# A change to a kernel

A Trainium2 kernel in raw Bass. Each change is traced through the code before it is run; then its result is given, and at the end why.

## The inputs

From the reference program:

~~~python
kernel_name = 'mk_seq_postln_d1_jaxref_r4_79ec0b'
_drawn_inputs = setup_inputs
def setup_inputs(seed: int=0):
    np.random.seed(seed)
    _w = jnp.asarray
    def _L0_attn_setup():
        import jax, jax.numpy as jnp
        import numpy as np
        H = 16
        DK = 128
        DV = 128
        M = 64
        EPS = 1e-05
        CLAMP = 32.0
        ROPE_BASE = 10000.0
        def _rope(x, cos, sin):
            x1, x2 = jnp.split(x, 2, axis=-1)
            return jnp.concatenate([x1 * cos - x2 * sin, x2 * cos + x1 * sin], axis=-1)
        key = jax.random.key(seed)
        ks = jax.random.split(key, 9)
        B, T, D = (1, 512, 512)
        sc = 0.02
        return {'hidden_states': jax.random.normal(ks[0], (B, T, D), jnp.float32), 'Wq': jax.random.normal(ks[1], (H * DK, D), jnp.float32) * sc, 'Wk': jax.random.normal(ks[2], (H * DK, D), jnp.float32) * sc, 'Wv': jax.random.normal(ks[3], (H * DV, D), jnp.float32) * sc, 'Wg': jax.random.normal(ks[4], (H * DV, D), jnp.float32) * sc, 'Wo': jax.random.normal(ks[5], (D, H * DV), jnp.float32) * sc, 'Ws1': jax.random.normal(ks[6], (16, D), jnp.float32) * sc, 'Ws2': jax.random.normal(ks[7], (H * M, 16), jnp.float32) * sc, 'bs2': jnp.zeros((H * M,), jnp.float32), 'g_norm_weight': jnp.ones((DV,), jnp.float32)}
    _L0_attn_in = _L0_attn_setup()
    def _L0_ffn_setup():
        import jax, jax.numpy as jnp
        import numpy as np
        key = jax.random.key(seed)
        k1, k2, k3, k4 = jax.random.split(key, 4)
        B, S, D_IN, D_OUT = (4, 1024, 512, 512)
        x = jax.random.normal(k1, (B, S, D_IN), dtype=jnp.float32)
        weight = jax.random.normal(k2, (D_OUT, D_IN), dtype=jnp.float32) * 0.02
        scale_weight = jax.random.uniform(k3, (D_OUT,), dtype=jnp.float32, minval=0.5, maxval=1.5)
        bias = jax.random.normal(k4, (D_OUT,), dtype=jnp.float32) * 0.02
        return {'x': x, 'weight': weight, 'scale_weight': scale_weight, 'bias': bias}
    _L0_ffn_in = _L0_ffn_setup()
    _d = {'L0_attn_hidden_states': _L0_attn_in['hidden_states'], 'L0_attn_Wq': _L0_attn_in['Wq'], 'L0_attn_Wk': _L0_attn_in['Wk'], 'L0_attn_Wv': _L0_attn_in['Wv'], 'L0_attn_Wg': _L0_attn_in['Wg'], 'L0_attn_Wo': _L0_attn_in['Wo'], 'L0_attn_Ws1': _L0_attn_in['Ws1'], 'L0_attn_Ws2': _L0_attn_in['Ws2'], 'L0_attn_bs2': _L0_attn_in['bs2'], 'L0_attn_g_norm_weight': _L0_attn_in['g_norm_weight'], 'L0_ffn_weight': _L0_ffn_in['weight'], 'L0_ffn_scale_weight': _L0_ffn_in['scale_weight'], 'L0_ffn_bias': _L0_ffn_in['bias']}
    _x0 = _d['L0_attn_hidden_states']
    _d['L0_attn_hidden_states'] = jax.random.normal(jax.random.fold_in(jax.random.key(seed), 1), (4, 512, 512), dtype=_x0.dtype)
    del _x0
    return _d
def setup_inputs(seed=0):
    import zlib
    import numpy as np
    out = dict(_drawn_inputs(seed))
    spreads = {'L0_attn_bs2': (0.0, 0.8), 'L0_attn_g_norm_weight': (1.0, 0.2)}
    factors = {'L0_attn_Wq': 8.0,
     'L0_attn_Wk': 8.0,
     'L0_attn_Ws1': 8.0,
     'L0_attn_Ws2': 8.0,
     'L0_ffn_bias': 3.39}
    for name, (base, spread) in spreads.items():
        noise = np.random.default_rng([zlib.crc32(name.encode()), seed]).standard_normal(out[name].shape)
        drawn = base * np.exp(spread * noise) if base else spread * noise
        out[name] = jnp.asarray(drawn.astype(out[name].dtype))
    for name, factor in factors.items():
        out[name] = (out[name] * factor).astype(out[name].dtype)
    return out
~~~

## The kernel

This version passes the check below. Parts that the changes do not touch are left out, as marked.

~~~python
from contextlib import ExitStack
import concourse.bass as bass
from concourse import mybir
P = 128
BATCH, T, D = 4, 512, 512
HEADS, DK, DV, M = 16, 128, 128, 64
RANK = 16
HG = 4
GROUPS = HEADS // HG
CB = T // P
CHUNKS = BATCH * CB
STEPS = GROUPS * CHUNKS
KT = D // P
F = HG * DK
H = HG * M
CLAMP, EPS = 32.0, 1e-5
SCALE = DK ** -0.5
WQ, WK, WV, WG, WO = range(5)
# ... lines 19 to 30 left out
def gated_slot_attention_block(nc, hs_cols, hs_rows, w_groups, ws1, small_in, ffn_w, ffn_scale, ffn_bias, out):
    with ExitStack() as ctx:
        def sb(name, cols, dt=F32):
            return ctx.enter_context(nc.sbuf_tensor(name, [P, cols], dt))
        def bank(name):
            return ctx.enter_context(nc.psum_tensor(name, [P, 512], F32))
        def sem(name):
            return ctx.enter_context(nc.semaphore(name))
        x_dram = nc.dram_tensor("x_scratch", (1 + CHUNKS + STEPS, P, D), F32, kind="Internal").ap()
        s_dram = nc.dram_tensor("s_scratch", (P, H), F32, kind="Internal").ap()
        o_dram, k_dram = [nc.dram_tensor(n, (P, F), F32, kind="Internal").ap() for n in ("o_scratch", "k_scratch")]
        w_hi = [sb(f"w_hi{m}", KT * F, F32R) for m in range(4)]
        w_lo = [sb(f"w_lo{m}", KT * F, F32R) for m in range(4)]
        wo_hi, wo_lo = sb("wo_hi", HG * D, F32R), sb("wo_lo", HG * D, F32R)
        w_raw = [sb(f"w_raw{s}", KT * F) for s in range(2)]
        ws2_part = sb("ws2_part", HEADS * M, F32R)
        wf_hi, wf_lo = w_hi[WQ], w_lo[WQ]
        small = sb("small_ops", TABLE_COLS)
        cos_t, sin_t, keep, ident, gn, one_row, u_of_own, u_of_hi, w_of_own, w_of_hi = [
            small[:, a:b] for a, b in SMALL.values() if b <= TABLE_COLS]
        o_turning = sb("o_turning", 2 * F)
        o_blocks, oT_raw = o_turning[:, 0:F], o_turning[:, F:2 * F]
        ws2_raw = o_turning[:, :]
        ones = sb("ones", P)
        minus_half = sb("minus_half", HG)
        ws1_raw = sb("ws1_raw", KT * 64)
        ws1_split = sb("ws1_split", KT * P, F32R)
        u_rounded, u_scaled = sb("u_rounded", 2 * P, F32R), sb("u_scaled", 2 * P)
        u_all = sb("u_all", CHUNKS * P, F32R)
        masked, w2_and_sq = [sb(n, F)[:, :] for n in ("masked", "w2_and_sq")]
        gate = [sb(f"gate{s}", F)[:, :] for s in range(2)]
        kv = [sb(f"kv{s}", 2 * F)[:, :] for s in range(2)]
        prob, okT, s_clip = [sb(n, H)[:, :] for n in ("prob", "okT", "s_clip")]
        es = [sb(f"es{s}", H)[:, :] for s in range(2)]
        hs_raw = [sb(f"hs_raw{s}", KT * P) for s in range(2)]
        scale_row = hs_raw[0]
        hs_hi = [sb(f"hs_hi{s}", KT * 2 * P, F32R) for s in range(2)]
        hs_lo = [sb(f"hs_lo{s}", KT * 2 * P, F32R) for s in range(2)]
        qT, kT = [[sb(f"{n}{s}", HG * 2 * P) for s in range(2)] for n in ("qT", "kT")]
        k_blocks = sb("k_blocks", F)
        rope_a, rope_b = sb("rope_a", F), sb("rope_b", F)
        esT = [sb(f"esT{s}", 2 * H) for s in range(2)]
        enzT = sb("enzT", H)
        cumsT = [sb(f"cumsT{s}", H) for s in range(2)]
        ok_max, p_sum, sum_sq = sb("ok_max", HG), sb("p_sum", HG), sb("sum_sq", HG)
        eps_sum, var, rms = sb("eps_sum", HG), sb("var", HG), sb("rms", HG)
        pT, states, s1 = sb("pT", H), sb("states", 2 * H), sb("s1", H)
        o_gated = sb("o_gated", F)
        oT = sb("oT", 2 * F, F32R)
        oT_hi, oT_lo = oT[:, 0:F], oT[:, F:2 * F]
        last_oT_hi, last_oT_lo = u_all[:, 0:F], u_all[:, F:2 * F]
        ws2_low = oT
        part = [sb(f"part{s}", D) for s in range(2)]
        bank_qv, bank_kg, bank_t, bank_a, bank_c, bank_e = [
            bank(n) for n in ("bank_qv", "bank_kg", "bank_t", "bank_a", "bank_c", "bank_e")]
        s1_acc = bank_e[:, 0:H]
        bank_wo = ctx.enter_context(nc.psum_tensor("bank_wo", [P, 1024], F32))
        bank_s, bank_o = bank_wo[:, 0:512], bank_wo[:, 512:1024]
        slots_acc = okT_acc = bank_wo[:, H:2 * H]
        ok_acc = bank_wo[:, 512:512 + H]
        u_acc = bank_wo[:, 512:512 + 2 * P]
        def w2_of(h):
            start = 512 * (h % 2) + P * (h // 2)
            return bank_wo[:, start:start + P]
        def o_of(h):
            start = 512 * (h % 2) + H + P * (h // 2)
            return bank_wo[:, start:start + P]
        def okT_of(h):
            rows, at = slice(64 * (h % 2), 64 * (h % 2) + 64), H + P * (h // 2)
            return bank_wo[rows, at:at + P]
        def paired(bank_half):
            return bank_wo[:, :].rearrange("p (e k r x) -> p e k r x", e=2, k=2, x=P)[:, :, bank_half, :, :]
        def by_parity(ap):
            return ap.rearrange("p (r e x) -> p e r x", e=2, x=P)
        LAST = 4
        bias_row = rope_b
        def quarters(t):
            return [t[:, D * s:D * s + D] for s in range(LAST)]
        x_row, x1, x1T_hi, x1T_lo = [quarters(t) for t in (w_raw[1], w_raw[0], w_hi[2], w_lo[2])]
        x1_bias, y_row, z = [[t[:, :] for t in four] for four in (
            (qT[0][:, 0:D], kv[0][:, 0:D], kv[1][:, 0:D], qT[0][:, D:2 * D]), (kT[0][:, 0:D], kv[0][:, D:2 * D], kv[1][:, D:2 * D], w2_and_sq), (gate[0], gate[1], masked, rope_a))]
        banks_T, banks_ffn = (bank_c, bank_e, bank_a, bank_s), (bank_qv, bank_kg, bank_t, bank_o)
        def bank_g(n):
            return bank_qv if n == 2 else bank_kg
        FIRST, SECOND = 0, 1
        STATS, MEAN_VAR, VAR_EPS, NEG_MEAN, RSTD, SHIFT, ROWS = range(7)
        norms = []
# ... lines 118 to 123 stand in the diff
        first_hs_in = sem("first_hs_in")
        first_hi_made, first_lo_made = sem("first_hi_made"), sem("first_lo_made")
        stored = [sem(f"stored{s}") for s in range(2)]
        hs_in = [sem(f"hs_in{s}") for s in range(2)]
        w_in = [sem(f"w_in{s}") for s in range(2)]
        halves_set, ones_set, ws2_made = sem("halves_set"), sem("ones_set"), sem("ws2_made")
        u_mm, u_hi_made, u_made = sem("u_mm"), sem("u_hi_made"), sem("u_made")
        ws1_hi_made, ws1_lo_made = sem("ws1_hi_made"), sem("ws1_lo_made")
        hs_hi_made, hs_lo_made = sem("hs_hi_made"), sem("hs_lo_made")
        w_hi_made, wq_lo_made, wk_lo_made, wv_lo_made, wg_lo_made, wo_hi_made, wo_lo_made = [
            sem(n) for n in ("w_hi_made", "wq_lo_made", "wk_lo_made", "wv_lo_made", "wg_lo_made", "wo_hi_made",
                             "wo_lo_made")]
        q_mm, k_mm, v_mm, g_mm, s_mm, out_mm = [sem(n) for n in ("q_mm", "k_mm", "v_mm", "g_mm", "s_mm", "out_mm")]
        a_mm, okT_mm, w2_mm, o_mm, states_mm, sT_mm = [
            sem(n) for n in ("a_mm", "okT_mm", "w2_mm", "o_mm", "states_mm", "sT_mm")]
        enzT_made = sem("enzT_made")
        s_blocks_made, s_blocks_out, s1_in = [sem(n) for n in ("s_blocks_made", "s_blocks_out", "s1_in")]
        pT_mm, ok_mm, oT_mm, s1_mm = [sem(n) for n in ("pT_mm", "ok_mm", "oT_mm", "s1_mm")]
        s1_made, k_states_made = sem("s1_made"), sem("k_states_made")
        q_turned, q_summed, k_turned, k_summed = [sem(n) for n in ("q_turned", "q_summed", "k_turned", "k_summed")]
        v_made, states_made, a_masked, w2_masked = [
            sem(n) for n in ("v_made", "states_made", "a_masked", "w2_masked")]
        th_made, gate_made, s_clipped, es_made, sT_clipped, esT_made, cumsT_made = [
            sem(n) for n in ("th_made", "gate_made", "s_clipped", "es_made", "sT_clipped", "esT_made", "cumsT_made")]
        o_blocks_made, o_blocks_out, oT_in = [sem(n) for n in ("o_blocks_made", "o_blocks_out", "oT_in")]
        k_blocks_made, k_blocks_out, k_in = [sem(n) for n in ("k_blocks_made", "k_blocks_out", "k_in")]
        ok_scaled, ok_maxed, ok_shifted, prob_made, prob_summed, pT_made = [
            sem(n) for n in ("ok_scaled", "ok_maxed", "ok_shifted", "prob_made", "prob_summed", "pT_made")]
        o_squared, sq_summed, eps_scaled, var_made, rms_made, o_gated_made, o_norm_made = [
            sem(n) for n in ("o_squared", "sq_summed", "eps_scaled", "var_made", "rms_made", "o_gated_made",
                             "o_norm_made")]
        oT_hi_made, oT_lo_made, part_made = sem("oT_hi_made"), sem("oT_lo_made"), sem("part_made")
        bias_in, wf_scaled_made, wf_hi_made, wf_lo_made = [
            sem(n) for n in ("bias_in", "wf_scaled_made", "wf_hi_made", "wf_lo_made")]
        x_in = [sem(f"x_in{s}") for s in range(LAST)]
        z_out = [sem(f"z_out{s}") for s in range(LAST)]
        norm_sems = [[sem(f"{name}_{what}_made") for what in
                      ("stats", "mean_var", "var_eps", "neg_mean", "rstd", "shift", "rows")]
                     for name in ("first", "second")]
        biased_made, x1T_mm, x1T_hi_made, x1T_lo_made, ffn_mm, y_made = [
            sem(n) for n in ("biased_made", "x1T_mm", "x1T_hi_made", "x1T_lo_made", "ffn_mm", "y_made")]
        LOOP_STORES = [STEPS // 2, STEPS // 2]
# ... lines 166 to 226 left out
        def has_low_rank(i):
            return i % 2 == 1 and i + 3 <= CHUNKS
# ... lines 229 to 242 left out
        def last_phase(eng, lag_max, tick, begin=LAST, before=LAST, after={}):
            for t in range(begin, before):
                tick(t, t % LAST)
                if t in after:
                    after[t]()
            with eng.Fori(before // LAST, CHUNKS // LAST) as r:
                for s in range(LAST):
                    tick(r * LAST + s, s)
            for t in range(CHUNKS, CHUNKS + lag_max):
                tick(t, t % LAST)
        def staged(t, s, lag):
            return t - lag, (s - lag) % LAST, not isinstance(t, int) or 0 <= t - lag < CHUNKS
# ... lines 255 to 258 left out
        def _(sp):
# ... lines 260 to 292 left out
            def row_free(j):
                sp.wait_ge(norm_sems[FIRST][ROWS], j + (1 - LAST))
            def store_part(j):
                sp.wait_ge(part_made, j)
                sp.dma_start(x_dram[j + CHUNKS], part[j % 2][:, :]).then_inc(stored[j % 2], 16)
# ... lines 298 to 330 left out
            def step(u, g, b, c, last, left):
# ... lines 332 to 335 left out
                if left == 1:
                    sp.wait_ge(wf_hi_made, 1)
                    sp.wait_ge(wf_lo_made, 1)
                    for j in range(LAST):
# ... lines 340 to 344 left out
                if i + 4 <= STEPS:
                    sp.wait_ge(hs_hi_made, i + 2)
                    sp.wait_ge(hs_lo_made, i + 2)
                    load_hs(c % 2, (i + 3) % CHUNKS)
                if c == 0 and last:
                    load_w(WQ, g + 1)
                    load_w(WK, g + 1)
                if i > 2:
                    store_part(i - 2)
                if i == 1:
                    store_k(1)
                    load_k(1, 0)
                if c == 2 and last:
                    sp.wait_ge(wq_lo_made, g + 1)
                    load_w(WV, g + 1)
                if i > 1:
                    store_o(i - 1)
                if i > 1:
                    load_o(i - 1)
                if c == 2 and last:
                    sp.wait_ge(wk_lo_made, g + 1)
                    load_w(WG, g + 1)
                if i > 2:
                    sp.wait_ge(stored[i % 2], parts_of(i - 2) * 16)
                load_x(i % 2, hs_rows[i - 1] if i <= CHUNKS else x_dram[i])
                if c == 3 and last:
                    sp.wait_ge(wg_lo_made, g + 1)
                    load_w(WO, g + 1)
                s_here, k_last = has_state(c) and not s1_on_pe(i), k_after_p(b, c, last)
                if s_here:
                    store_s(carried(u, c) - 1)
                if k_last:
                    load_s(carried(u, c) - 1)
                if left and c != CB - 2:
                    store_k(state_no(i + 1))
                if s_here and not k_last:
                    load_s(carried(u, c) - 1)
                if left and c != CB - 2:
                    load_k(state_no(i + 1), (c + 1) % 2)
            all_steps_in_line(step)
            for j in range(LAST, 2 * LAST):
                row_free(j)
                load_row(j, j % LAST)
            store_part(STEPS - 1)
            store_part(STEPS)
            for s in range(2):
                sp.wait_ge(stored[s], 16 * LOOP_STORES[s])
            with sp.Fori(2, CHUNKS // LAST) as r:
# ... lines 393 to 400 stand in the diff
            pool.memset(ones[:, :], 1.0).then_inc(ones_set, 1)
            def hs_split(j):
                raw = hs_first if j == 1 else hs_raw[(j - 1) % 2]
                pool.wait_ge(hs_hi_made, j)
                pool.tensor_tensor(in_pair(hs_lo, j), tiles_of(raw[:, :]),
                                   in_pair(hs_hi, j).bitcast(F32), ALU.subtract).then_inc(hs_lo_made, 1)
            def q_sum(n, parts=ropes):
                pair, half = half_of(n)
                pool.wait_ge(q_turned, n)
                pool.tensor_tensor(qT[pair % 2][:, F * half:F * half + F], parts[0], parts[1], ALU.add
                                   ).then_inc(q_summed, 1)
            def k_sum(n, parts=ropes):
                pair, half = half_of(n)
                pool.wait_ge(k_turned, n)
                pool.tensor_tensor(kT[pair % 2][:, F * half:F * half + F], parts[0], parts[1], ALU.add
                                   ).then_inc(k_summed, 1)
            def low_part(m, n, made, sums):
                pool.wait_ge(cumsT_made, 2 * sums)
                pool.wait_ge(w_hi_made, n)
                for k in range(KT):
                    cols = slice(F * k, F * k + F)
                    piece = pool.tensor_tensor(w_lo[m][:, cols], w_raw[SLOT[m]][:, cols], w_hi[m][:, cols].bitcast(F32),
                                               ALU.subtract)
                piece.then_inc(made, 1)
            def scale_ffn(sums):
                pool.wait_ge(cumsT_made, 2 * sums)
                pool.wait_ge(w_in[1], 16 * FFN_RAW_IN)
                pool.wait_ge(scale_in, 16)
                for k in range(KT):
                    cols = slice(D * k, D * k + D)
                    pool.tensor_tensor(w_raw[1][:, cols], w_raw[1][:, cols], scale_row[:, :], ALU.mult
                                       ).then_inc(wf_scaled_made, 1)
            def split_ffn(sums):
                pool.wait_ge(cumsT_made, 2 * sums)
                pool.wait_ge(wf_hi_made, 1)
                for k in range(KT):
                    cols = slice(D * k, D * k + D)
                    piece = pool.tensor_tensor(wf_lo[:, cols], w_raw[1][:, cols], wf_hi[:, cols].bitcast(F32), ALU.subtract)
                piece.then_inc(wf_lo_made, 1)
            hs_split(1)
            hs_split(2)
            q_sum(1)
            q_sum(2, second_ropes)
# ... lines 444 to 448 left out
            def tick(t, s):
                j, slot, there = staged(t, s, 2)
                if there:
                    pool.wait_ge(norm_sems[FIRST][ROWS], j + 1)
                    pool.tensor_tensor(x1_bias[slot], x1[slot], bias_row[:, :], ALU.add).then_inc(biased_made, 1)
                for which, lag in ((FIRST, 0), (SECOND, 4)):
                    j, slot, there = staged(t, s, lag)
                    if there:
                        var_eps, rstd = norms[which][VAR_EPS][slot], norms[which][RSTD][slot]
                        pool.wait_ge(norm_sems[which][VAR_EPS], j + 1)
                        pool.tensor_tensor(rstd[:, :], var_eps[:, :], minus_half[:, 0:1], ALU.pow
                                           ).then_inc(norm_sems[which][RSTD], 1)
            def o_norm(j):
# ... lines 462 to 465 left out
                pool.tensor_tensor(per_head(o_gated[:, :]), per_head(o_gated[:, :]), over_columns(rms[:, :], DV),
                                   ALU.mult).then_inc(o_norm_made, 1)
# ... lines 468 to 499 left out
        def _(act):
            def copy(dst, src, scale=1.0):
                return act.activation(dst, src, ACT.Copy, scale=scale)
            def u_hi(n, chunks=1):
# ... lines 504 to 506 left out
                cols = slice(0, P * chunks)
                act.activation(u_rounded[:, cols], u_acc[:, cols], ACT.Identity, bias=one_row
                               ).then_inc(u_hi_made, chunks)
                copy(u_scaled[:, cols], u_acc[:, cols], u_of_own).then_inc(u_hi_made, chunks)
# ... lines 511 to 536 left out
                act.wait_ge(wait, n)
                copy(dst, src).then_inc(made, 1)
            act.dma_start(first_raw[WQ][0], w_groups[0, WQ][:, first_cols(0)]).then_inc(first_in[WQ][0], 16)
            act.wait_ge(halves_set, 1)
            copy(sum_sq[:, :], minus_half[:, :])
            first_hs_split()
            hs_split(2)
            first_hi(WQ)
            first_hi(WK)
            act.wait_ge(const_in, 16)
            u_hi(2, 2)
            act.wait_ge(ws1_in, 16)
            copy(ws1_of(0), ws1_tiles()).then_inc(ws1_hi_made, 1)
            first_hi(WV)
            act.wait_ge(ws2_in, 16)
            ws2_hi(0, H)
            first_hi(WG)
            hs_split(3)
            from_bank(all_v(0), per_block(bank_qv[:, :]), v_mm, 1, v_made)
            hs_split(4)
            exp_s(0, 1)
            act.wait_ge(g_mm, 1)
            act.activation(gate[0][:, :], bank_kg[:, :], ACT.Tanh, scale=0.5).then_inc(th_made, 1)
            exp_sT(0)
            from_bank(all_v(1), per_block(bank_c[:, :]), v_mm, 2, v_made)
            ws2_hi(H, GROUPS * H)
            def rows(which, j, slot, src, dst):
                neg_mean, rstd, shift = [norms[which][k][slot] for k in (NEG_MEAN, RSTD, SHIFT)]
                act.wait_ge(norm_sems[which][RSTD], j + 1)
                act.activation(shift[:, :], neg_mean[:, :], ACT.Copy, scale=rstd[:, 0:1]
                               ).then_inc(norm_sems[which][SHIFT], 1)
                act.wait_ge(norm_sems[which][SHIFT], j + 1)
                act.activation(dst, src, ACT.Identity, bias=shift[:, 0:1], scale=rstd[:, 0:1]
                               ).then_inc(norm_sems[which][ROWS], 1)
            def turned_x1(j, slot):
                act.wait_ge(x1T_mm, j + 1)
                copy(x1T_hi[slot], banks_T[slot][:, :]).then_inc(x1T_hi_made, 1)
            def tick(t, s, turn=True):
                j, slot, there = staged(t, s, 1)
                if there and turn:
                    turned_x1(j, slot)
                j, slot, there = staged(t, s, 0)
# ... lines 579 to 585 stand in the diff
                    act.wait_ge(norm_sems[SECOND][ROWS], j + 1)
                    act.dma_start(out[j], z[slot]).then_inc(z_out[slot], 16)
            def step(u, g, b, c, last, left):
                i, n = done(u, c), done(u, c, 1)
                if c % 2 and i + 4 <= STEPS:
                    hs_split(i + 3)
                if not left:
                    turned_x1(0, 0)
                if has_low_rank(i):
                    u_hi(i + 3, 2)
                if c == 1 and b == 0:
                    if g:
                        act.wait_ge(out_mm, i - 2)
                    act.wait_ge(w_in[0], wo_in(g) * 16)
                    copy(wo_hi[:, :], w_raw[0][:, :], gn).then_inc(wo_hi_made, 1)
                if last and c == 1:
                    act.wait_ge(q_mm, i + 2)
                    w_split(WQ, next_raw_in(WQ, g))
                if left == CB - 2:
                    act.wait_ge(wf_scaled_made, KT)
                    act.wait_ge(q_mm, STEPS)
                    copy(wf_hi[:, :], w_raw[1][:, :]).then_inc(wf_hi_made, 1)
                if last and c == 1:
                    act.wait_ge(k_mm, i + 2)
                    w_split(WK, next_raw_in(WK, g))
                def k_states():
                    from_bank(state_of(states, 0), state_of(bank_c, 0), states_mm, carried(u, c), k_states_made)
                if has_state(c) and i > 1:
                    k_states()
                act.wait_ge(ok_shifted, i)
                act.activation(prob, prob, ACT.Exp).then_inc(prob_made, 1)
                if not left:
                    tick(2, 2)
                def round_oT():
                    if i == 2:
                        act.wait_ge(ws2_made, 6)
                    if i > 2:
                        act.wait_ge(out_mm, i - 2)
                    if i > 1:
                        from_bank(per_block(oT_hi), turned_blocks(oT_raw), oT_in, 16 * (i - 1), oT_hi_made)
                if left:
                    exp_s((c + 1) % 2, n)
# ... lines 628 to 666 left out
            last_phase(act, 4, tick, begin=5, before=2 * LAST)
        @block.vector
        def _(dve):
            def minus_hi(dst, src, hi):
                return dve.tensor_tensor(dst, src, hi.bitcast(F32), ALU.subtract)
            def u_lo(n, chunks=1):
                dve.wait_ge(u_hi_made, 2 * n)
                cols = slice(0, P * chunks)
                dve.scalar_tensor_tensor(u_all[:, P * (n - chunks):P * n], u_rounded[:, cols].bitcast(F32), u_of_hi,
                                         u_scaled[:, cols], ALU.mult, ALU.add).then_inc(u_made, chunks)
            def ws2_lo(a, b, n):
                dve.wait_ge(ws2_made, n)
                dve.scalar_tensor_tensor(ws2_part[:, a:b], ws2_low[:, a:b].bitcast(F32), w_of_hi,
                                         ws2_raw[:, a:b], ALU.mult, ALU.add).then_inc(ws2_made, 1)
# ... lines 681 to 685 left out
            def rotate(n, bank_in, turned, parts):
# ... lines 687 to 689 left out
                dve.tensor_tensor(parts[0].rearrange(two_heads, h=2), bank_in[:, :].rearrange(two_heads, h=2),
                                  over_heads(cos_t[:, at], 2), ALU.mult)
                for to, off in ((slice(0, 64), slice(64, P)), (slice(64, P), slice(0, 64))):
                    last = dve.tensor_tensor(parts[1][to, :].rearrange(two_heads, h=2),
                                             bank_in[off, :].rearrange(two_heads, h=2),
                                             sin_t[to, at].unsqueeze(1).broadcast_to([64, 2, 2 * P]), ALU.mult)
# ... lines 696 to 705 left out
            def low_half(m, n, made, half):
                dve.wait_ge(w_hi_made, n)
                cols = slice(KT * F // 2 * half, KT * F // 2 * (half + 1))
                part_made = minus_hi(w_lo[m][:, cols], w_raw[SLOT[m]][:, cols], w_hi[m][:, cols])
                if half:
                    part_made.then_inc(made, 1)
            def wo_low_half(g, half):
                dve.wait_ge(wo_hi_made, g + 1)
                cols = slice(HG * D // 2 * half, HG * D // 2 * (half + 1))
                dve.scalar_tensor_tensor(wo_lo[:, cols], w_raw[0][:, cols], gn, wo_hi[:, cols].bitcast(F32),
                                         ALU.mult, ALU.subtract).then_inc(wo_lo_made, 1)
# ... lines 717 to 726 left out
            def make_gate(slot, n):
                dve.wait_ge(th_made, n)
                dve.scalar_tensor_tensor(gate[slot][:, :], gate[slot][:, :], 1.0, bank_g(n)[:, :], ALU.add, ALU.mult
                                         ).then_inc(gate_made, 1)
            def sum_es(slot, n, first):
# ... lines 732 to 734 left out
                for r in range(2):
                    initial = 0.0 if first else cumsT[1 - slot][:, P * r + P - 1:P * r + P]
                    cols = slice(P * r, P * r + P)
                    dve.tensor_tensor_scan(cumsT[slot][:, cols], ones[:, :], esT_of(n, r), initial, ALU.mult, ALU.add
# ... lines 739 to 742 left out
            def mask_a(n):
                dve.wait_ge(a_mm, n)
                dve.tensor_tensor(per_head(masked[:, :]), per_head(bank_a[:, :]), over_heads(keep), ALU.mult
                                  ).then_inc(a_masked, 1)
            def add_part(j, bank_out):
                dve.wait_ge(out_mm, j)
                dve.wait_ge(part_in[j % 2], parts_of(j) * 16)
                dve.tensor_tensor(part[j % 2][:, :], bank_out[:, :], part[j % 2][:, :], ALU.add
# ... lines 751 to 764 left out
                dve.wait_ge(o_norm_made, j)
                if j == 1:
                    dve.wait_ge(ws2_made, 6)
                if j > 1:
                    dve.wait_ge(o_blocks_out, 64 * (j - 1))
                dve.transpose(blocks_first(o_blocks), blocks(o_gated[:, :])).then_inc(o_blocks_made, 1)
            def mask_w2(n):
                dve.wait_ge(w2_mm, n)
                dve.tensor_tensor(by_parity(w2_and_sq), paired(0),
                                  keep.unsqueeze(1).unsqueeze(1).broadcast_to([P, 2, 2, P]), ALU.mult
                                  ).then_inc(w2_masked, 1)
            first_lo(WQ)
            first_lo(WK)
            dve.wait_ge(const_in, 16)
            rotate_q(1, bank_qv, q_summed, 0)
            rotate_q(2, bank_a, q_summed, 0, second_ropes)
            u_lo(2, 2)
            rotate_k(1, bank_kg, q_summed, 1)
            ws2_lo(0, H, 2)
            rotate_k(2, bank_c, q_summed, 2, second_ropes)
            first_lo(WV, 0, 2)
            clip(1)
            clip_turned(0)
            first_lo(WV, 2, 4)
            dve.wait_ge(ws1_hi_made, 1)
            minus_hi(ws1_of(1), ws1_tiles(), ws1_of(0)).then_inc(ws1_lo_made, 1)
            sum_es(0, 1, True)
            make_gate(0, 1)
            invert_sums(0, 1)
            mask_a(1)
            turn_k_blocks(1, 1)
            first_lo(WG)
            def stats(which, slot, row):
                dve.bn_stats(norms[which][STATS][slot][:, :], row).then_inc(norm_sems[which][STATS], 1)
            def mean_var(which, slot):
                dve.bn_aggr(norms[which][MEAN_VAR][slot][:, :], norms[which][STATS][slot][:, :]
                            ).then_inc(norm_sems[which][MEAN_VAR], 1)
            def norm_factors(which, j, slot):
                moments, var_eps, neg_mean = [norms[which][k][slot] for k in (MEAN_VAR, VAR_EPS, NEG_MEAN)]
                dve.wait_ge(norm_sems[which][MEAN_VAR], j + 1)
                dve.tensor_scalar(neg_mean[:, :], moments[:, 0:1], -1.0, None, ALU.mult)
                dve.tensor_scalar(var_eps[:, :], moments[:, 1:2], EPS, None, ALU.add
# ... lines 807 to 814 stand in the diff
                    stats(FIRST, slot, x_row[slot])
                if second[2]:
                    j, slot, _ = second
                    dve.wait_ge(ffn_mm, j + 1)
                    dve.wait_ge(biased_made, j + 1)
                    dve.tensor_tensor(y_row[slot], banks_ffn[slot][:, :], x1_bias[slot], ALU.add).then_inc(y_made, 1)
                    dve.wait_ge(y_made, j + 1)
                    stats(SECOND, slot, y_row[slot])
                if first[2]:
                    dve.wait_ge(norm_sems[FIRST][STATS], first[0] + 1)
                if second[2]:
                    dve.wait_ge(norm_sems[SECOND][STATS], second[0] + 1)
                if middle[2] and split:
                    j, slot, _ = middle
                    x1T_split(j, slot)
                for which, (j, slot, there) in ((FIRST, first), (SECOND, second)):
                    if there:
                        mean_var(which, slot)
                for which, (j, slot, there) in ((FIRST, first), (SECOND, second)):
                    if there:
                        norm_factors(which, j, slot)
            def step(u, g, b, c, last, left):
                i, n = done(u, c), done(u, c, 1)
                if i > 2 and left:
                    add_part(i - 2, bank_t)
                if i + 2 <= STEPS:
                    rotate_q(i + 2, bank_qv, k_summed, i + 1)
                if not left:
                    x1T_split(0, 0)
                if not left:
                    dve.wait_ge(enzT_made, i)
                dve.wait_ge(okT_mm, i)
                dve.scalar_tensor_tensor(okT, okT_acc, SCALE, enzT[:, :], ALU.mult, ALU.mult).then_inc(ok_scaled, 1)
                if not left:
                    add_part(i - 2, bank_t)
                if i > 1:
                    turn_blocks(i - 1)
                if c == 1 and b == 0:
                    wo_low_half(g, 0)
                if last and c == 1:
                    low_half(WQ, g * 4 + 1, wq_lo_made, 0)
                if last and c == 3:
# ... lines 857 to 864 left out
                dve.tensor_tensor(per_head(prob), per_head(ok_acc), over_columns(ok_max[:, :], M), ALU.subtract
# ... lines 866 to 875 left out
                def sum_p():
                    dve.wait_ge(prob_made, i)
                    dve.tensor_reduce(p_sum[:, :], per_head(prob), AX.X, ALU.add).then_inc(prob_summed, 1)
                    dve.wait_ge(prob_summed, i)
                    dve.scalar_tensor_tensor(eps_sum[:, :], p_sum[:, :], 4 * EPS, p_sum[:, :], ALU.mult, ALU.mult
# ... lines 881 to 896 left out
                dve.tensor_tensor(pT[:, :], bank_t[:, 0:H], enzT[:, :], ALU.mult).then_inc(pT_made, 1)
# ... lines 898 to 923 left out
                dve.tensor_tensor(by_parity(o_gated[:, :]), paired(1), by_parity(gate[c % 2]), ALU.mult
                                  ).then_inc(o_gated_made, 1)
                dve.tensor_reduce(sum_sq[:, :], per_head(w2_and_sq[:, :]), AX.X, ALU.add).then_inc(sq_summed, 1)
                dve.wait_ge(sq_summed, i)
                dve.wait_ge(eps_scaled, i)
                dve.scalar_tensor_tensor(var[:, :], sum_sq[:, :], 4.0 / DV, eps_sum[:, :], ALU.mult, ALU.add
# ... lines 930 to 946 left out
            last_phase(dve, 4, tick, begin=6, before=2 * LAST)
        @block.tensor
        def _(pe):
            def product(dst, lhs, rhs, start=True, stop=True, **kw):
                for n, (x, y) in enumerate(((lhs[0], rhs[0]), (lhs[0], rhs[1]), (lhs[1], rhs[0]))):
                    mm = pe.matmul(dst, x, y, start=start and n == 0, stop=stop and n == 2, **kw)
                return mm
            def cols(pair, a, n):
                return tuple(t[:, a:a + n] for t in pair)
            def chunk_tile(j, k):
                buffer, e = pair_of(j)
                return cols((hs_hi[buffer], hs_lo[buffer]), 2 * P * k + P * e, P)
            def project_turned(m, n, dst, first_lows=None):
                pair, half = half_of(n)
                for k in range(KT):
                    if first_lows is not None:
                        pe.wait_ge(first_lo_made, first_lows + k + 1)
                    hi, lo = cols((hs_hi[pair % 2], hs_lo[pair % 2]), 2 * P * k, 2 * P)
# ... lines 965 to 973 left out
            def project(m, dst, j):
                for k in range(KT):
                    mm = product(dst[:, :], chunk_tile(j, k),
                                 cols((w_hi[m], w_lo[m]), F * k, F), start=k == 0, stop=k == KT - 1)
                return mm
            def turned_logits(n, g):
# ... lines 980 to 982 left out
                at = P * ((n - 1) % CHUNKS)
# ... lines 984 to 1000 left out
            def low_rank_pair(n):
                pair, _ = half_of(n)
                for k in range(KT):
                    hi, lo = cols((hs_hi[pair % 2], hs_lo[pair % 2]), 2 * P * k, 2 * P)
# ... lines 1005 to 1016 left out
                    pe.wait_ge(first_in[m][k], 16)
                    mm = pe.matmul(dst[:, :], hs_first[:, P * k:P * k + P], first_raw[m][k], start=k == 0,
                                   stop=k == KT - 1)
                return mm
            def first_queries(dsts):
                for k in range(KT):
                    pe.wait_ge(first_in[WQ][k], 16)
                    for e, hs in enumerate((hs_first, hs_raw[1])):
                        if k == 0 and e == 1:
                            pe.wait_ge(hs_in[1], hs_loaded(2))
                        for half, dst in enumerate(dsts):
                            for x in range(2):
                                head = slice(P * (2 * half + x), P * (2 * half + x) + P)
                                at = P * (2 * x + e)
                                mm = pe.matmul(dst[:, at:at + P], first_raw[WQ][k][:, head], hs[:, P * k:P * k + P],
                                               start=k == 0 and at == 0, stop=k == KT - 1, skip_group_check=True)
                            if k == KT - 1 and e == 1:
                                mm.then_inc(q_mm, 1)
            pe.wait_ge(ones_set, 1)
            for warm_up in range(8):
                pe.matmul(bank_t[:, 0:P], ones[:, :], ones[:, :], start=True, stop=True)
            pe.wait_ge(first_hs_in, 16)
            first_queries((bank_qv, bank_a))
            pe.wait_ge(ws1_in, 16)
            low_rank(hs_first, 0)
            low_rank(hs_raw[1], 1)
            pe.wait_ge(hs_hi_made, 2)
            pe.wait_ge(hs_lo_made, 2)
            project_turned(WK, 1, bank_kg, KT * WK).then_inc(k_mm, 1)
            project_turned(WK, 2, bank_c).then_inc(k_mm, 1)
            pe.wait_ge(const_in, 16)
            pe.wait_ge(q_turned, 1)
            first_project(WV, bank_qv).then_inc(v_mm, 1)
            pe.wait_ge(ws2_made, 3)
            pe.wait_ge(u_made, 1)
            pe.matmul(slots_acc, u_all[:, 0:P], ws2_part[:, 0:H], start=True, stop=True).then_inc(s_mm, 1)
            turned_logits(1, 0)
            pe.wait_ge(k_turned, 1)
            first_project(WG, bank_kg).then_inc(g_mm, 1)
            pe.wait_ge(q_turned, 2)
            scores(1)
            pe.wait_ge(k_turned, 2)
            pe.wait_ge(first_lo_made, KT * WV + KT)
# ... lines 1060 to 1065 stand in the diff
                mm.then_inc(ffn_mm, 1)
            def turn_x1(j, slot):
                pe.wait_ge(norm_sems[FIRST][ROWS], j + 1)
                for k in range(KT):
                    mm = pe.transpose(banks_T[slot][:, P * k:P * k + P], x1[slot][:, P * k:P * k + P], ident)
                mm.then_inc(x1T_mm, 1)
            def tick(t, s):
                j, slot, there = staged(t, s, 2)
                if there:
                    ffn(j, slot)
                j, slot, there = staged(t, s, 0)
                if there:
                    turn_x1(j, slot)
            def step(u, g, b, c, last, left):
                i, n = done(u, c), done(u, c, 1)
                now, nxt = c % 2, (c + 1) % 2
                w_set = (g * 4 + 8) if last and c == CB - 1 else g * 4 + 4
                if i + 2 <= STEPS:
                    pair, _ = half_of(i + 2)
                    pe.wait_ge(hs_hi_made, 2 * pair + 2)
                    pe.wait_ge(hs_lo_made, 2 * pair + 2)
                    pe.wait_ge(v_made, i)
                    if last and c == 2:
                        pe.wait_ge(w_hi_made, g * 4 + 1)
                        pe.wait_ge(wq_lo_made, g + 1)
                    if i == 1:
                        pe.wait_ge(first_lo_made, KT * WQ + KT)
                    if i == 2:
                        pe.wait_ge(gate_made, 2)
                    project_turned(WQ, i + 2, bank_qv).then_inc(q_mm, 1)
                if left == 1:
                    pe.wait_ge(v_made, i)
                    project(WV, bank_qv, n).then_inc(v_mm, 1)
                if has_low_rank(i):
                    pe.wait_ge(ws1_lo_made, 1)
                    if i > 1:
                        pe.wait_ge(o_gated_made, i - 1)
                    low_rank_pair(i + 2)
                if i > 1:
                    pe.wait_ge(o_gated_made, i - 1)
                pe.wait_ge(a_masked, i)
                if c:
# ... lines 1108 to 1134 left out
                def project_out(j):
# ... lines 1136 to 1139 left out
                    for h in range(HG):
                        mm = product(bank_t[:, :], cols((oT_hi, oT_lo), P * h, P), cols((wo_hi, wo_lo), D * h, D),
# ... lines 1142 to 1164 left out
                if left:
                    if last and c == CB - 1:
                        pe.wait_ge(ws2_made, 6)
                    u_cols = slice(P * (i % CHUNKS), P * (i % CHUNKS) + P)
# ... lines 1169 to 1182 left out
                if left:
                    if i == 1:
                        pe.wait_ge(q_turned, 3)
                    elif i + 2 <= STEPS:
# ... lines 1187 to 1227 left out
                elif left and i > 1:
                    project_out(i - 1)
                elif not left:
# ... lines 1231 to 1250 left out
            def last_out(j, dst, split):
                pe.wait_ge(oT_lo_made, j)
                for h in range(HG):
                    mm = product(dst[:, :], cols(split, P * h, P), cols((wo_hi, wo_lo), D * h, D),
# ... lines 1255 to 1262 left out
            last_phase(pe, 2, tick, begin=6, before=2 * LAST)
def kernel(**inputs):
# ... lines 1265 to 1269 left out
    hs = arr("L0_attn_hidden_states").reshape(CHUNKS, P, D)
    hs_cols = hs.reshape(CHUNKS, P, KT, P).transpose(0, 3, 2, 1).reshape(CHUNKS, P, KT * P)
    def grouped(w):
        return w.reshape(GROUPS, F, KT, P).transpose(0, 3, 2, 1).reshape(GROUPS, P, KT * F)
    wo = arr("L0_attn_Wo").reshape(D, GROUPS, HG, DV).transpose(1, 3, 2, 0).reshape(GROUPS, P, HG * D)
# ... lines 1275 to 1305 left out
    arrays = {
# ... lines 1307 to 1311 left out
        "ffn_w": arr("L0_ffn_weight").reshape(D, KT, P).transpose(2, 1, 0).reshape(P, KT * D),
# ... lines 1313 to 1318 left out
    out = nc.dram_tensor("out", (CHUNKS, P, D), F32, kind="ExternalOutput").ap()
    gated_slot_attention_block(nc, *args, out)
    result = run_bass_kernel_spmd(nc, [arrays], core_ids=[0])
    return result.results[0]["out"].reshape(BATCH, T, D)
~~~

## The check

Each version is built for the chip and then run in the instruction-level simulator with its race detector on. The run must end, and the outputs must be finite and agree with the reference within bounds. A version can fail by a data race, a semaphore race, a deadlock, NaN or inf, wrong values, a read of memory that it has not written, or a refusal by the build. The simulator fills memory that was never written with NaN and refuses most reads of bytes that still belong to an earlier tile. The race detector takes semaphore waits and drains, with what follows from them, as order. Queue order serves between TensorE's matmuls and transposes, except in the row-tile case below; on another engine it does not order a compute instruction's write after an earlier compute instruction's read, whatever the distance. It also counts as data races, when nothing orders them, two engines on one PSUM bank and 32-partition quadrant, reads included; two matmuls from different row tiles of one tiling mode into one bank and quadrant; and two Pool instructions in which different Q7 cores both read or both write the same 16 partitions, the cores being counted from each operand's start partition. A wait on an engine's compute instruction covers its earlier compute instructions. Most reads of SBUF or PSUM bytes last written under another tensor's name are refused, padding included.

## Change 1, to the kernel above

~~~diff
--- before.py
+++ after.py
@@ -118,6 +118,12 @@
         for name in ("first", "second"):
             four = [sb(f"{name}_norm{s}", 12) for s in range(LAST)]
             norms.append([[t[:, a:z] for t in four] for a, z in ((0, 6), (6, 8), (8, 9), (9, 10), (10, 11), (11, 12))])
+        last_stats = sb("last_stats", 12)
+        def is_last_row(j):
+            return isinstance(j, int) and j == CHUNKS - 1
+        last_banks = (banks_ffn[LAST - 1], banks_ffn[0])
+        def row_half(t, e):
+            return t[:, D // 2 * e:D // 2 * e + D // 2]
         const_in, ws1_in, ws2_in, scale_in = sem("const_in"), sem("ws1_in"), sem("ws2_in"), sem("scale_in")
         part_in = [sem(f"part_in{s}") for s in range(2)]
         first_in = [[sem(f"first_in{m}_{k}") for k in range(KT)] for m in range(4)]
@@ -393,8 +399,10 @@
                 for s in range(LAST):
                     row_free(r * LAST + s)
                     load_row(r * LAST + s, s)
+            sp.wait_ge(norm_sems[SECOND][ROWS], CHUNKS + 1)
+            sp.dma_start(row_half(out[CHUNKS - 1], 1), row_half(z[LAST - 1], 1)).then_inc(z_out[LAST - 1], 16)
             for s in range(LAST):
-                sp.wait_ge(z_out[s], 16 * CHUNKS // LAST)
+                sp.wait_ge(z_out[s], 16 * CHUNKS // LAST + (16 if s == LAST - 1 else 0))
         @block.gpsimd
         def _(pool):
             pool.memset(minus_half[:, :], -0.5).then_inc(halves_set, 1)
@@ -579,7 +587,10 @@
                 if there:
                     rows(FIRST, j, slot, x_row[slot], x1[slot])
                 j, slot, there = staged(t, s, 4)
-                if there:
+                if there and is_last_row(j):
+                    act.wait_ge(norm_sems[SECOND][ROWS], j + 1)
+                    act.dma_start(row_half(out[j], 0), row_half(z[slot], 0)).then_inc(z_out[slot], 16)
+                elif there:
                     if not isinstance(j, int) or j >= LAST:
                         act.wait_ge(z_out[slot], (j - slot) * (16 // LAST))
                     rows(SECOND, j, slot, y_row[slot], z[slot])
@@ -807,8 +818,31 @@
                                   ).then_inc(norm_sems[which][VAR_EPS], 1)
             def x1T_split(j, slot):
                 lo(x1T_lo[slot], banks_T[slot][:, :], x1T_hi[slot], x1T_hi_made, j + 1, x1T_lo_made)
+            def last_row(j, slot):
+                moments, rstd = norms[SECOND][MEAN_VAR][slot], norms[SECOND][RSTD][slot]
+                dve.wait_ge(biased_made, j + 1)
+                for e in range(2):
+                    dve.wait_ge(ffn_mm, j + 1 + e)
+                    dve.tensor_tensor(row_half(y_row[slot], e), row_half(last_banks[e], e), row_half(x1_bias[slot], e),
+                                      ALU.add).then_inc(y_made, 1)
+                    dve.wait_ge(y_made, j + 1 + e)
+                    dve.bn_stats(last_stats[:, 6 * e:6 * e + 6], row_half(y_row[slot], e)
+                                 ).then_inc(norm_sems[SECOND][STATS], 1)
+                dve.wait_ge(norm_sems[SECOND][STATS], j + 2)
+                dve.bn_aggr(moments[:, :], last_stats[:, :]).then_inc(norm_sems[SECOND][MEAN_VAR], 1)
+                dve.wait_ge(norm_sems[SECOND][MEAN_VAR], j + 1)
+                dve.tensor_scalar(norms[SECOND][VAR_EPS][slot][:, :], moments[:, 1:2], EPS, None, ALU.add
+                                  ).then_inc(norm_sems[SECOND][VAR_EPS], 1)
+                dve.wait_ge(norm_sems[SECOND][RSTD], j + 1)
+                dve.wait_ge(z_out[slot], (j - slot) * (16 // LAST))
+                for e in range(2):
+                    dve.tensor_scalar(row_half(z[slot], e), row_half(y_row[slot], e), moments[:, 0:1], rstd[:, 0:1],
+                                      ALU.subtract, ALU.mult).then_inc(norm_sems[SECOND][ROWS], 1)
             def tick(t, s, split=True):
                 first, second, middle = [staged(t, s, lag) for lag in (0, 4, 2)]
+                if second[2] and is_last_row(second[0]):
+                    last_row(second[0], second[1])
+                    return
                 if first[2]:
                     j, slot, _ = first
                     dve.wait_ge(x_in[slot], (j - slot) * (16 // LAST) + 16)
@@ -1060,6 +1094,16 @@
             project(WV, bank_c, 2).then_inc(v_mm, 1)
             def ffn(j, slot):
                 pe.wait_ge(x1T_lo_made, j + 1)
+                if is_last_row(j):
+                    for e in range(2):
+                        if e:
+                            pe.wait_ge(y_made, CHUNKS - LAST + 1)
+                        for k in range(KT):
+                            mm = product(row_half(last_banks[e], e), cols((x1T_hi[slot], x1T_lo[slot]), P * k, P),
+                                         cols((wf_hi, wf_lo), D * k + D // 2 * e, D // 2), start=k == 0,
+                                         stop=k == KT - 1)
+                        mm.then_inc(ffn_mm, 1)
+                    return
                 for k in range(KT):
                     mm = product(banks_ffn[slot][:, :], cols((x1T_hi[slot], x1T_lo[slot]), P * k, P),
                                  cols((wf_hi, wf_lo), D * k, D), start=k == 0, stop=k == KT - 1)
~~~

### Trace

1. The hunks in order.
 - Setup: adds SBUF `last_stats` (12 fp32 columns), `is_last_row`, `last_banks = (banks_ffn[3], banks_ffn[0])` = (`bank_o`, `bank_qv`), and `row_half` (256 columns).
 - SP: waits second ROWS >= CHUNKS+1 = 17, stores the upper half of `z[3]`, and raises the final wait on `z_out[3]` from 64 to 80.
 - ACT tick: for j = 15, waits ROWS >= 16 and stores the lower half, with no `rows`.
 - DVE: `last_row` replaces the ordinary tick at second = 15.
 - PE `ffn`: for j = 15, two half-width products into the two banks, with `ffn_mm` incremented twice.

2. When does j = 15 arise as an int? `last_phase` runs `tick(t, t % LAST)` in Python for t from CHUNKS = 16 to 16+lag_max-1. PE uses lag 2 and lag_max 2: t = 17 gives j = 15, slot (1-2)%4 = 3. DVE uses lag 4 and lag_max 4: t = 19 gives j = 15, slot 3. ACT t = 19 also gives j = 15, slot 3. Inside `Fori`, t is not an int, and the largest value there is 3*4+3 = 15, so second j reaches only 11 and PE lag 2 reaches 13. Every row 15 therefore takes the new path, and no looped row does.

3. What does the DVE early return skip? At t = 19, first = 19 is absent (0 <= 19 < 16 is false) and middle = 17 is absent. Only second exists, so no other work is lost. `last_phase(dve, 4, ...)` ends there, and nothing follows on that phase.

4. PE banks. e = 0 writes `bank_o` columns 0:256; e = 1 writes `bank_qv` columns 256:512. The lhs is a 128-column slice, the rhs 256 columns of `wf` at D*k + 256*e, so each half gets the right weights, and the halves' sum order over k is unchanged. `start` at k = 0 clears the bank; the Trainium skill's PSUM page says the clear covers the whole 2 KiB bank, but each bank holds one group, so no partial sum is disturbed.

5. Who last read `bank_o` before e = 0? Row 11 used `bank_o` (slot 3) and DVE read it in tick 15 (y_made 12). The ordinary ffn prints no wait of its own for its bank, only `x1T_lo_made >= j+1`. In DVE tick t, `x1T_split` for middle j = t-2 follows the second row's add for t-4, with waits on STATS in between. For j = 15, x1T_lo_made 16 is incremented at DVE tick 17, after the add of row 13, and long after row 11. Closed: the wait covers earlier DVE instructions.

6. `bank_qv` before e = 1: it is slot 0's bank, used by row 12. DVE reads row 12's product at tick 16, incrementing y_made to 13. PE waits y_made >= CHUNKS-LAST+1 = 13. The x1T_lo wait of 16 already comes at tick 17, so it is redundant and cannot deadlock: row 12 needs ffn_mm 13 and biased 13, both available earlier. Is y_made incremented once per row in the prior rows? The printed line does one increment, so row 12 gives exactly 13.

7. Could PE's half e = 1 collide with DVE reading e = 0? The banks are distinct: `bank_o` is the second half of `bank_wo`, columns 512:1024, its own 2 KiB bank; `bank_qv` is another. DVE at tick 18 reads row 14's `bank_t`, slot 2. Disjoint. ACT's last `turned_x1` is for j = 15 on `banks_T[3] = bank_s`, the other half of `bank_wo`; a different bank.

8. Is the matmul source ready? `x1T_hi[3]` is covered through x1T_lo made from it. `wf_lo` was used by earlier rows. `ffn_mm` goes to 16 after e = 0 and 17 after e = 1. DVE waits j+1+e = 16 and 17. Increments come from one in-order engine, so no ambiguity.

9. `last_row`, DVE. Wait biased_made >= 16 is met by Pool tick t = 17 if Pool's lag_max covers it; Pool's lag 2 for the `x1_bias` add and `SECOND` lag 4 are printed; the Pool `last_phase` call is left out, but the old row 15 needed both. `y_row[3] = w2_and_sq`, or more exactly the quarters listed: y_row = (kT[0][:,0:D], kv[0][:,D:2D], kv[1][:,D:2D], w2_and_sq); slot 3 is `w2_and_sq`. Its earlier reader was ACT's `rows(SECOND, 11)`, at ACT tick 15. Does DVE know of that? The ordinary add at slot 3 prints no direct wait either: it depends on ffn_mm(j), which follows x1T chain: ACT's tick 17 does `turned_x1(16)`... precisely, PE ffn 15 waits x1T_lo 16, made after x1T_hi_made 16, which ACT issues at tick 16 before that tick's second row 12 and after row 11's ACT work at tick 15. Semaphore on ACT covers its earlier instructions. Closed.

10. Statistics. `bn_stats` on 256 columns writes 6 values per half to `last_stats[:, 0:6]` and `[:, 6:12]`; both are fully written before `bn_aggr` reads 12. STATS goes 15 -> 16 -> 17; the wait j+2 = 17 covers both. The aggregate of the two halves is the row's mean and variance. Is `bn_aggr` over a flat 12-column operand accepted? The old call passed 6; whether two groups are read as such from a 2-D operand is something the Trainium skill does not say. A 6-value record per group is the form the old code already aggregates, and two records laid end to end are the plain extension.

11. `moments` for slot 3 was last read for row 11: DVE's own `tensor_scalar` instructions at tick 15. Rewriting at tick 19 needs order of a write after a read on one engine. var_eps's increment is awaited by Pool, whose RSTD 12 is awaited by ACT before row 11's work, then through step 9's chain. `neg_mean`'s read precedes var_eps in the queue, so the wait covers it. Closed.

12. VAR_EPS is 16 after `last_row`; Pool waits 16 and writes `rstd`, RSTD 16. Pool overwriting `rstd[3]` after ACT's row 11 read: ordered through VAR_EPS 16, which follows DVE's ffn wait. DVE writing `var_eps[3]` after Pool read it for row 11: same chain. DVE waits RSTD >= 16.

13. The final scaling: (y - mean) * rstd with two [P,1] fp32 scalars, both SBUF, same dtype; `z[3] = rope_a`. The wait `z_out[3] >= (15-3)*4 = 48` means rows 3, 7, 11 stored (16 each). Correct. ROWS goes 15 -> 16 -> 17, but rows 0..14 increment on ACT and row 15 on DVE. Is ROWS 16 reachable only after row 14's? If DVE's two increments could land before ACT's row 14 one, ACT's wait could be met by a different mix. Row 14 on ACT runs at tick 18: rows increments ROWS to 15 and ACT then waits ROWS >= 15 before its store.

14. Is DVE's ROWS increment ordered after ACT's row 14 increment? DVE's chain: RSTD 16 from Pool needs only VAR_EPS 16 from DVE; Pool does not wait for ACT's row 14. ffn row 15 waits x1T for row 15, from ACT tick 16, which precedes tick 18. biased 16 follows FIRST ROWS 16, at ACT tick 15. z_out[3] 48 is row 11's store. None follows ACT tick 18. So DVE may increment ROWS (14 -> 15) while ACT has not finished row 14.

15. The consequence: ACT's wait for row 14, ROWS >= 15, may be met by DVE's first increment rather than by ACT's own `rows(SECOND, 14)`. Then the store of `z[2]` would run before the activation writing it completes. In real time ACT's row 14 is far earlier, since DVE's row 15 spans many waits after, but nothing orders them. SP's wait for 17 is the full total and is safe; ACT's 16 could likewise be met by both of DVE's halves with row 14 absent, though ACT's own earlier wait intervenes.

16. Weighing: data paths, banks and values close. The open item is `norm_sems[SECOND][ROWS]`, incremented by two engines with no order between row 14's ACT increment and row 15's DVE increments, while ACT waits for 15. The detector takes only waits as order, so a wait that different increments can meet is the expected report on every schedule. The forecast is a semaphore race, with the `bn_aggr` form a lesser doubt.

Verdict before the run: it fails with a semaphore race (chance of passing: 14 in 100).

### Result

The version failed with a semaphore race.

~~~text
SemaphoreRace: DVE (I-8090) increments semaphore 232:second_rows_made from 15 to 16 and is not ordered after Activation (I-4193)'s wait for it >= 13, which can be met by Activation (I-4191) (incremented it to 13) and also by this update: on hardware the wait may pass after either.
~~~

## Trying a fix

Steps 14 and 15 found it: DVE's first `last_row` ROWS increment (15 to 16) has no order after ACT's increment to 13 or its row 12 wait for 13. The repair must put both DVE increments behind ACT's fifteen; a wait for j = 15 does that.

~~~diff
--- before.py
+++ after.py
@@ -836,4 +836,5 @@
                 dve.wait_ge(norm_sems[SECOND][RSTD], j + 1)
                 dve.wait_ge(z_out[slot], (j - slot) * (16 // LAST))
+                dve.wait_ge(norm_sems[SECOND][ROWS], j)
                 for e in range(2):
                     dve.tensor_scalar(row_half(z[slot], e), row_half(y_row[slot], e), moments[:, 0:1], rstd[:, 0:1],
~~~

Only ACT's fifteen increments can meet the new wait, so DVE's two follow every increment that ACT's waits for 13, 14 and 15 count. ACT's row 14 needs RSTD 15 and an old store, nothing from `last_row`, so no deadlock arises. The waits for 16 and 17 remain exact, and `z_out[3]` gains its last increments behind both. A fault elsewhere that this one hid is the remaining risk. Chance of passing: 90 in 100.

The patched version passed the check.

The run confirms the cure within the check; the patched version was not run on a chip. Keeping one shared count, it gives up any overlap of the final scaling with ACT's row 14. "The repair must" is too strong: a semaphore of its own for DVE's two increments would serve too by the same rule, with the row 15 waits of ACT and SP moved to it. "Behind both" is loose to the point of being false for ACT's store, which waits for 16, not 17.

## Why change 1 failed

An increment that a wait for at least a count did not count is safe when it is ordered after that wait, or after the increments that the wait counted; where every increment is 1, as here, it races when it is ordered after neither.

Before the change ACT alone incremented `norm_sems[SECOND][ROWS]`, each time behind its own wait for the row before.

The code allows harm on a chip too: if ACT lags, its `dma_start` for row 12 may issue before `z[0]` is written. Not run.

The trace in hindsight. The forecast was right. Step 14 decided it: none of DVE's prerequisites reaches ACT's later ticks.

Step 16 says "no order between row 14's ACT increment and row 15's DVE increments, while ACT waits for 15". That is true but too narrow: rows 12 and 13 are unordered as well. Step 9 already held the fact, since `turned_x1(15, 3)` comes before row 12's `rows` in tick 16.

Step 9's "ACT's tick 17 does `turned_x1(16)`" is false: that tick does none, and row 15 is turned in tick 16.

Step 16's "The detector takes only waits as order" is false: drains and the queue order of TensorE count too. Nor is a wait on a semaphore that two engines increment always reported; it is safe where the rule above holds.

Step 15's "ACT's row 14 is far earlier" was a guess about timing. The pass of the patched version settles step 10's `bn_aggr` doubt for the build and simulator only.

To carry over. When a change moves the last iterations' increments of a counted semaphore to another engine, trace the latest point on the old engine that the new increments are ordered behind. Then check every wait on that count beyond that point, not only the final one. Such a wait is still safe if the new increments that it does not count are ordered after the increments that it does count.
